# A change to a kernel

A Trainium2 kernel in raw Bass. Each change is traced through the code before it is run; then its result is given, and at the end why.

## The inputs

From the reference program:

~~~python
kernel_name = 'mk_seq_postln_d1_jaxref_r8_8279a6'
~~~

The reference program's inputs, by name, type and shape:

~~~text
L0_attn_hidden_states: float32 [8, 512, 256]
L0_attn_Wq: float32 [256, 256]
L0_attn_Wk: float32 [256, 256]
L0_attn_Wv: float32 [256, 256]
L0_attn_Wo: float32 [256, 256]
L0_attn_Wg1: float32 [8, 256]
L0_attn_Wg2: float32 [256, 8]
L0_attn_o_norm_weight: float32 [8]
L0_ffn_shared_w1: float32 [2, 256, 176]
L0_ffn_shared_b1: float32 [2, 176]
L0_ffn_shared_w2: float32 [2, 176, 256]
L0_ffn_shared_b2: float32 [2, 256]
L0_ffn_routed_w1: float32 [16, 256, 176]
L0_ffn_routed_b1: float32 [16, 176]
L0_ffn_routed_w2: float32 [16, 176, 256]
L0_ffn_routed_b2: float32 [16, 256]
L0_ffn_centroids: float32 [16, 256]
L0_ffn_bias: float32 [16]
~~~

## The kernel

This version passes the check below. Parts that the changes do not touch are left out, as marked.

~~~python
import struct
from contextlib import ExitStack
import concourse.bass as bass
from concourse import mybir
from concourse.alu_op_type import AluOpType as ALU
ACT = mybir.ActivationFunctionType
AX = mybir.AxisListType
F32 = mybir.dt.float32
F16 = mybir.dt.float16
BF16 = mybir.dt.bfloat16
I32 = mybir.dt.int32
P = 128
B, S, D = 8, 512, 256
H, HD = 32, 8
CHUNK, TOPK = 32, 4
NCH = S // CHUNK
NT = S // P
KT = D // P
CPT = P // CHUNK
KORDER = (0, 1, 3, 2)
HG = 4
NG = H // HG
SLOTS = 4
HW = 64
CR = SLOTS * HD
QW = D + D + D + HD
NE, NS, DF, KR = 16, 2, 176, 4
FS, FR = NS * DF, NE * DF
NSH = 3
CHUNKS = [(0, P), (P, P), (2 * P, FS - 2 * P)] + [(FS + P * i, P) for i in range(FR // P)]
NC = len(CHUNKS)
# ... lines 32 to 44 left out
SW = 1280
NU = 5
TU = NG * NU
RING = 2
PAIRS = [n % 2 if n <= 2 * NU else (1, 0, 2)[n % 3] for n in range(TU)]
BACK = [next((k for k in range(1, n + 1) if PAIRS[n - k] == PAIRS[n]), 0) for n in range(TU)]
C_FIRST, C_TOPK, C_MAX, C_LATE = (0, 3), (3, 11), (11, 24), (24, 25)
MAX_STEPS = 1
MU = TU // MAX_STEPS
MC = (C_MAX[1] - C_MAX[0]) // MAX_STEPS
# ... lines 55 to 61 stand in the diff
    return DEALT[u * len(DEALT) // MU:(u + 1) * len(DEALT) // MU]
C_ID, C_COS, C_SIN, C_AVG, C_BM, C_GM, C_ONW, C_RB, C_B1 = 0, 128, 144, 160, 164, 180, 244, 245, 261
C_W = C_B1 + NC
# ... lines 65 to 68 left out
GRING = 4
R_SEL, R_MAX = CR, CR + NCH
UNITS2 = struct.unpack("f", struct.pack("ee", UNIT, UNIT))[0]
FREE = [u for u in range(TU // 2, MU) if all(part != 2 for _, part in dealt(u - 1))][0:2 * NT:2]
# ... lines 73 to 76 left out
def gates_landed(m, c):
    g = m * (NC - NSH) + c - NSH
    return sum(len(gate_pieces(NSH + n % (NC - NSH))) for n in range(g % GRING, g + 1, GRING))
GP = 2 * NE + NS
GT = 64 + GP
def build(nc, xT_d, x_d, wa_d, wg2_d, wo_d, w1_d, w2_d, cent_d, b2_d, cf_d, ch_d, cg_d, out_d, gates_d, rows_d):
    with ExitStack() as ctx:
        def sb(name, shape, dt=F32):
            return ctx.enter_context(nc.sbuf_tensor(name, shape, dt))
        def sem(name):
            return ctx.enter_context(nc.semaphore(name))
        W1 = sb("W1", [P, 2, KT, FS + FR], F16)
        W2 = sb("W2", [P, 2, NC, D], F16)
        WA = sb("WA", [P, KT, QW])
        WO = sb("WO", [P, KT, D])
        CENT = sb("CENT", [P, 2, KT, NE], F16)
        WG2 = sb("WG2", [P, D])
        CF = sb("CF", [P, C_W])
        CH = sb("CH", [P, H_W], F16)
        CG = sb("CG", [P, G_W], BF16)
        xT = sb("xT", [P, KT, S])
        UK = sb("UK", [P, 6144])
        UQ = sb("UQ", [P, HG * SW])
        EK = UK[:, 0:4096].bitcast(F16).rearrange("p (t h w) -> p t h w", t=NT, h=H)
        rot = UK[:, 4096:6144].rearrange("p (t c) -> p t c", t=NT)
        EQ = UQ[:, 0:4096].bitcast(F16).rearrange("p (t h w) -> p t h w", t=NT, h=H)
        PT = (UK[:, 0:HG * SW].rearrange("p (h w) -> p h w", h=HG),
# ... lines 104 to 121 left out
        qf = qET[:, :, :].rearrange("p a s -> p (a s)").bitcast(F32)
        aT = qf[:, 0:1024].rearrange("p (k s) -> p k s", k=KT)
        ropew = qf[:, 1024:3072].rearrange("p (t c) -> p t c", t=NT)
        kz = sb("kz", [P, H // 2, S], F16)
        CM = sb("CM", [P, H, SW // CHUNK])
# ... lines 127 to 136 left out
        x1n = sb("x1n", [P, NT, D])
        x1T = sb("x1T", [P, 2, KT, S], F16)
        er = sb("er", [P, NT, NE])
        CENTF = er[:, 0:KT, :]
# ... lines 141 to 146 left out
        GR = sb("GR", [P, S])
        g1T = sb("g1T", [P, D])[0:ROW_G1 + HD, :]
        gTp = GR[0:GT, 0:S // 2].bitcast(F16)
        B2 = GR[0:GT, S // 2:S // 2 + D // 2].bitcast(F16)
        gF = sb("gF", [NE, S])
        gB = sb("gB", [P, GRING, S])
        hr = sb("hr", [P, 2, S])
        B2F = hr[0:GT, 0, 0:D]
        hp = sb("hp", [P, 2, 2, S], F16)
        PS = ctx.enter_context(nc.psum_tensor("PS", [P, 8, 512], F32))
        PSH = PS[:, :, :].bitcast(F16)
        BK_H, BK_Y, BK_G = (4, 5), 6, 2
        KM = D
# ... lines 160 to 166 left out
        onw = CF[:, C_ONW:C_ONW + 1]
        rbias = CF[:, C_RB:C_RB + NE]
        b1 = CF[:, C_B1:C_B1 + NC]
        identh = CH[:, H_ID:H_ID + P]
        ind = CH[:, H_IND:H_IND + 64].rearrange("p (t n) -> p t n", t=NT)
# ... lines 172 to 184 stand in the diff
        pe_proj = sem("pe_proj")
        pe_v = sem("pe_v")
# ... lines 187 to 241 left out
        s_gB = [sem(f"s_gB{n}") for n in range(GRING)]
# ... lines 243 to 249 left out
        dve_out = sem("dve_out")
# ... lines 251 to 256 left out
        N_CONST, N_SMALL = 4, 5
        @block.sync
        def _(sp):
            sp.sem_inc(s_out, 16)
            sp.dma_start(xT[:, :, :], xT_d[0:1].rearrange("o (k p) s -> p (o k) s", p=P)).then_inc(s_xT, 16)
# ... lines 262 to 278 stand in the diff
                settled_wait(sp, pool_v, (b + 1) * NG + 1)
                sp.dma_start(x[:, :, :], x_d[bass.ds(b, 1)].rearrange("o (t p) d -> p (o t) d", p=P)).then_inc(s_x, 16)
            def store(b):
                settled_wait(sp, dve_out, (b + 1) * NT)
                sp.dma_start(out_d[bass.ds(b, 1)].rearrange("o (t p) d -> p (o t) d", p=P), x1n[:, :, :]).then_inc(s_out, 16)
            def selection_out(b):
                for n in range(2):
                    sp.wait_ge(act_sel, 2 * b + n + 1)
                    sp.dma_start(rows_d[16 * n:16 * n + 16].rearrange("(q h) n s -> (h n) q s", q=2), stage_sel[n]).then_inc(s_sel, 16)
            def bias_rows(b, n):
                pairs = slice(H // 4 * n, H // 4 * (n + 1))
                if n == 0:
                    sp.wait_ge(s_sel, 32 * (b + 1))
                sp.wait_ge(pe_mx, b * TU + TU // 2 * (n + 1) + 1)
                for e in range(2):
                    r = 64 * e + R_SEL
                    sp.dma_start(qET[r:r + NCH, pairs, :], rows_d[HALF * n:HALF * (n + 1)].rearrange("(a e) n s -> e n a s", e=2)[e]
                                 ).then_inc(s_rows[n], 16)
                sp.wait_ge((act_neg, dve_neg)[n], b + 1)
                for e in range(2):
                    r = 64 * e + R_MAX
                    sp.dma_start(qET[r:r + 1, pairs, :], negT[e::2, n, :]).then_inc(s_rows[n], 16)
            def spread_gates(m):
                sp.wait_ge(act_gF, m + 1)
                sp.dma_start(gates_d[m % 2], gF[:, :]).then_inc(s_gd, 16)
                sp.wait_ge(s_gd, 16 * m + 16)
                for c in range(NSH, NC):
                    if m < B - 2 and c == NSH + GRING:
                        sp.wait_ge(pe_g1, m + 2)
# ... lines 308 to 313 left out
                    if g >= GRING:
                        sp.wait_ge(s_gated, g - GRING + 2)
                    for p0, p1, e in gate_pieces(c):
                        sp.dma_start(gB[p0:p1, g % GRING, :], gates_d[m % 2, e:e + 1, :].to_broadcast([p1 - p0, S])
                                     ).then_inc(s_gB[g % GRING], 16)
# ... lines 319 to 324 stand in the diff
            for b in range(1, B):
                spread_gates(b - 1)
# ... lines 327 to 331 left out
            sp.wait_ge(s_out, 16 * B + 16)
        @block.tensor
        def _(pe):
# ... lines 335 to 338 left out
            pe.wait_ge(s_const, 16 * N_CONST)
            def project_v(b, j):
                if j == 0:
                    pe.wait_ge(s_xT, 16 * b + 16)
                for k in range(KT):
                    mm = pe.matmul(PS[:, BK_Y + j // 2, (j % 2) * D:(j % 2 + 1) * D], xT[:, k, j * P:(j + 1) * P],
                                   WA[:, k, 2 * D:3 * D], start=(k == 0), stop=(k == KT - 1))
                if j % 2:
                    mm.then_inc(pe_v, 1)
            def project_qk(b, j):
                for k in range(KT):
                    mm = pe.matmul(PS[:, j, :], xT[:, k, j * P:(j + 1) * P], WA[:, k, 0:2 * D],
                                   start=(k == 0), stop=(k == KT - 1))
# ... lines 352 to 374 left out
            def chunk_gates(b):
                pe.wait_ge(act_qT, (b + 1) * KT)
                pe.wait_ge(dve_kb, (b + 1) * KT)
# ... lines 378 to 383 left out
            def stack(E, bank, g, done):
# ... lines 385 to 388 left out
                mm.then_inc(done, 1)
            def max_unit(g, r, d):
# ... lines 391 to 409 left out
                for a, t, o in tiles:
                    for half in range(2):
                        rows, w = slice(64 * half, 64 * half + 64), P * (t + 1)
                        mm = pe.matmul(PS[:, r + half, o:o + w], qET[rows, a, t * P:(t + 1) * P], kz[rows, a, 0:w],
                                       start=False, stop=True, skip_group_check=True, tile_position=(64 * half, 0))
                mm.then_inc(pe_mx, 1)
            def key_unit(g, r, d):
# ... lines 417 to 420 left out
                elif d < HG:
# ... lines 422 to 424 left out
                for a, t, o in tiles:
                    for half in range(2):
                        rows, w = slice(64 * half, 64 * half + 64), S - P * t
                        mm = pe.matmul(PS[:, r + half, o:o + w], kz[rows, a, t * P:(t + 1) * P], qET[rows, a, t * P:S],
                                       start=True, stop=True, tile_position=(64 * half, 0))
                mm.then_inc(pe_sc, 1)
            def x1_transpose(m):
                pe.wait_ge(dve_ln, (m + 1) * NT)
                for k in range(KT):
                    for j in range(NT):
# ... lines 435 to 440 stand in the diff
                for j in range(NT):
                    for n, (k, a, c) in enumerate((k, a, c) for k in range(KT) for a, c in ((0, 0), (0, 1), (1, 0))):
                        mm = pe.matmul(PS[:, BK_Y, j * NE:(j + 1) * NE], x1T[:, a, k, j * P:(j + 1) * P], CENT[:, c, k, :],
                                       start=(n == 0), stop=(n == 3 * KT - 1))
                mm.then_inc(pe_rt, 1)
            def gate_rows(m):
# ... lines 447 to 450 left out
                for j in range(NT):
                    mm = pe.transpose(PSH[0:GT, BK_Y + 1, j * P:(j + 1) * P],
                                      gsp[:, j].rearrange("p e c -> p (e c)")[:, 0:GT], identh)
                mm.then_inc(pe_gT, 1)
            def open_outputs(m):
                pe.wait_ge(act_gF, m + 1)
                pe.wait_ge(act_gT, m + 1)
                for j in range(NT):
                    pe.matmul(PS[:, BK_Y + j // 2, (j % 2) * D:(j % 2 + 1) * D], gTp[:, j * P:(j + 1) * P], B2,
                              start=(j % 2 == 0), stop=False, skip_group_check=True)
            def hidden_cols(c):
                return CHUNKS[c] if isinstance(c, int) else (FS + (c - NSH) * P, P)
            def up(m, c, part):
                f0, w = hidden_cols(c)
                if part == 0:
                    pe.wait_ge(s_hid, m * NC + c + 1)
                for n in (2 * part, 2 * part + 1):
                    k, (a, e) = n // 3, ((0, 0), (0, 1), (1, 0))[n % 3]
                    mm = pe.matmul(PS[0:w, BK_H[c % 2], :], W1[:, a, k, bass.ds(f0, w)], x1T[:, e, k, :],
                                   start=(n == 0), stop=(n == 5))
                if part == 2:
                    mm.then_inc(pe_h, 1)
            def down(m, c, slot, j):
# ... lines 474 to 476 left out
                for a, e in ((0, 0), (0, 1), (1, 0)):
                    last = isinstance(c, int) and c == NC - 1 and (a, e) == (1, 0)
# ... lines 479 to 483 left out
            def turn(b, m, more):
                if m is not None:
# ... lines 486 to 492 left out
                if m is not None:
                    router(m)
                    for part in range(3):
                        up(m, 0, part)
                chunk_gates(b)
                if m is not None:
                    for part in range(3):
                        up(m, 1, part)
                pe.wait_ge(act_v, 2 * b + 2)
                if m is not None:
                    gate_rows(m)
                rank_rows(b)
                if m is not None:
                    for part in range(3):
                        up(m, 2, part)
                    open_outputs(m)
                    for j in range(NT):
# ... lines 510 to 518 stand in the diff
                    for u in range(2):
                        n = b * NG + i * 2 + u
                        if m is not None:
                            c = i * 2 + C_TOPK[0] + u
                            for part in range(3):
                                up(m, c, part)
# ... lines 525 to 530 left out
                        if m is not None:
                            for j in range(NT):
                                down(m, c - 1, (C_TOPK[0] + u - 1) % 2, j)
                def selection_rows(c, n):
                    pe.wait_ge(dve_sel, b + 1)
                    if m is not None:
# ... lines 537 to 588 left out
                def unit(g, d):
                    n = g * NU + d
                    if n < RING:
                        pe.wait_ge(dve_cm, (b + 1) * TU + n + 1)
                    if BACK[n]:
                        pe.wait_ge(act_p, b * TU + n + 1 + RING - BACK[n])
                    if n == PAIRS.index(2) and m is not None:
                        pe.wait_ge(dve_z, 2 * m + 3)
                    if n == TU // 2:
                        pe.wait_ge(s_rows[1], 64 * (b + 1))
                    key_unit(g, PAIRS[n], d)
# ... lines 600 to 611 left out
                def to_tokens(g):
                    n = b * NG + g
                    pe.wait_ge(dve_o, n + 1 + 1)
                    pe.wait_ge(dve_otok, n + 1)
                    for j in range(NT):
# ... lines 617 to 623 stand in the diff
                        outputs(g - 1, gs - 1, t)
                        if t + 3 < NU:
# ... lines 626 to 631 stand in the diff
                late_down(NC - 3, (2, 3))
                unit(0, 3)
                late_down(NC - 2, (0, 1))
                unit(0, 4)
                late_down(NC - 2, (2, 3))
                unit(1, 0)
                if m is not None:
                    pe.wait_ge(s_hid, (m + 1) * NC + 2)
                outputs(0, 0, 0)
                unit(1, 1)
                late_down(NC - 1, (0, 1))
                unit(1, 2)
                outputs(0, 0, 1)
                unit(1, 3)
# ... lines 646 to 651 stand in the diff
                    for u in range(2):
                        group(i * 2 + 2 + u, 2 + u)
                if more:
# ... lines 655 to 659 left out
                def heads_out(k):
                    pe.wait_ge(act_p, (b + 1) * TU + RING)
                    pe.wait_ge(dve_on, b * (NG // 2) + (k + 1) * NG // 4)
                    if k:
                        pe.wait_ge(act_aT, b * KT + k)
                    for j in range(NT):
                        mm = pe.transpose(PS[:, BK_AT, j * P:(j + 1) * P], eg[:, j, k * P:(k + 1) * P], ident)
# ... lines 667 to 672 stand in the diff
                                       WO[:, k, :], start=(k == 0 and j % 2 == 0), stop=(k == KT - 1), skip_group_check=True)
                        if j % 2 and k == KT - 1:
                            mm.then_inc(pe_att, 1)
# ... lines 676 to 697 left out
            for c in (0, 1):
                for part in range(3):
                    up(m, c, part)
            gate_rows(m)
            open_outputs(m)
            for c in range(2, NC + 2):
                if c < NC:
                    for part in range(3):
                        up(m, c, part)
# ... lines 707 to 709 left out
        def _(act):
            for credit in (act_kz, act_eq):
                act.sem_inc(credit, 1)
# ... lines 713 to 727 stand in the diff
                act.wait_ge(pool_hp, m * NC + c + 1)
                bias = b1[0:w, c:c + 1] if isinstance(c, int) else b1[:, bass.ds(c, 1)]
                nc.scalar.activation(hr[0:w, slot, :], PS[0:w, BK_H[c % 2], :], ACT.Relu, bias=bias).then_inc(s_hid, 1)
            def high(m, c, slot):
# ... lines 732 to 737 left out
                nc.scalar.activation(hp[0:w, slot, 0, :], hr[0:w, slot, :], ACT.Copy).then_inc(s_high, 1)
            def chunks(m, first, last):
                for c in range(first, last):
                    relu(m, c, c % 2)
                    high(m, c, c % 2)
            def x1T_parts(m):
                for k in range(KT):
                    act.wait_ge(pe_x1T, m * KT + k + 1)
                    if k == 0:
                        act.wait_ge(pe_y, m * NC + 2)
                    nc.scalar.activation(x1T[:, 0, k, :], PS[:, 4 + k, :], ACT.Copy).then_inc(act_x1T, 1)
            def route(m):
                act.wait_ge(pe_rt, m + 1)
                nc.scalar.activation(er[:, :, :].rearrange("p t e -> p (t e)"), PS[:, BK_Y, 0:NT * NE], ACT.Exp,
                                     scale=-1.0).then_inc(act_rt, 1)
            def gate_rows(m):
# ... lines 754 to 756 left out
                nc.scalar.activation(gF[:, :], PS[0:NE, BK_Y, :], ACT.Copy).then_inc(act_gF, 1)
                act.wait_ge(pe_gT, m + 1)
                nc.scalar.activation(gTp, PSH[0:GT, BK_Y + 1, 0:S], ACT.Copy).then_inc(act_gT, 1)
            def stack_high(b, first, last):
                for j in range(first, last):
# ... lines 762 to 764 left out
                    for E, c0, s0, step in ((EQ, 0, 0, 1), (EK, D, 0, 2)):
                        src = rot[:, j, c0:c0 + D].rearrange("p (h d) -> p h d", h=H).unsqueeze(2).to_broadcast([P, H, 2, HD])
                        dst = E[:, j, :, 0:CR].rearrange("p h (s d) -> p h s d", s=SLOTS)[:, :, s0:s0 + step + 1:step, :]
                        nc.scalar.activation(dst, src, ACT.Copy).then_inc(act_e, 1)
# ... lines 769 to 779 left out
            def copy_v(b, i):
                act.wait_ge(pe_v, 2 * b + i + 1)
                act.wait_ge(dve_x1, 2 * b + 1)
                nc.scalar.activation(v[:, 2 * i:2 * i + 2, :].rearrange("p t d -> p (t d)"), PS[:, BK_Y + i, :],
                                     ACT.Copy).then_inc(act_v, 1)
            def rank_copy(b):
                act.wait_ge(pe_g1, b + 1)
                nc.scalar.activation(g1T, PS[0:ROW_G1 + HD, BK_G, 0:D], ACT.Copy).then_inc(act_g1, 1)
            def turn(b, m, more):
# ... lines 789 to 792 left out
                for k in range(KT):
                    act.wait_ge(pe_qT, b * KT + k + 1)
                    nc.scalar.activation(qT[:, k, :], PS[:, k, :], ACT.Copy).then_inc(act_qT, 1)
# ... lines 796 to 804 left out
                for i in range(0, NG // 2):
                    for u in range(2):
# ... lines 807 to 811 left out
                        nc.scalar.activation(kz[:, bass.ds(i * 4 + u * 2, 2), :],
                                             PSH[:, 2, :].rearrange("p (a s) -> p a s", a=2), ACT.Copy).then_inc(act_kz, 1)
                        act.wait_ge(pe_eq, n + 1)
                        nc.scalar.activation(qET[:, bass.ds(i * 4 + u * 2, 2), :],
                                             PSH[:, 3, :].rearrange("p (a s) -> p a s", a=2), ACT.Copy).then_inc(act_eq, 1)
                        if m is not None:
                            high(m, c, (C_TOPK[0] + u) % 2)
                def output_gate(bank, i):
                    act.wait_ge(pe_g, 2 * b + i + 1)
                    nc.scalar.activation(eg[:, 2 * i:2 * i + 2, :].rearrange("p t d -> p (t d)"), PS[:, bank, :], ACT.Tanh,
                                         scale=0.5).then_inc(act_eg, 1)
                for u in range(MC):
                    c = C_MAX[0] + u
                    other = BK_H[(c + 1) % 2]
                    if m is not None:
                        relu(m, c, c % 2)
                    if u in AT_SEL:
                        n = AT_SEL.index(u)
                        act.wait_ge(pe_sel, 2 * b + n + 1)
                        nc.scalar.activation(stage_sel[n], PSH[:, other, :].rearrange("p (q s) -> p q s", q=2),
                                             ACT.Copy, scale=-OFF).then_inc(act_sel, 1)
                    if u in AT_GATE:
                        output_gate(other, AT_GATE.index(u))
                    if u == AT_NEG:
                        act.wait_ge(pe_neg, 2 * b + 1)
# ... lines 837 to 842 stand in the diff
                        if d == 0:
                            act.wait_ge(pe_pv, b * NG + g + 1)
                        bank = (0, 2, BK_Y)[PAIRS[g * NU + d]]
                        src = PS[:, bank:bank + 2, :]
                        if d < HG:
                            o = 512 * (d // 2)
                            dst = PT[gs % 2][:, 2 * (d % 2):2 * (d % 2) + 2, o:o + 512]
                        else:
                            dst = PT[gs % 2].rearrange("p (a e) w -> p e a w", e=2)[:, :, :, 1024:SW]
                            src = src.rearrange("p e (a w) -> p e a w", a=2)
                        nc.scalar.activation(dst, src, ACT.Exp, scale=SCALE).then_inc(act_p, 1)
# ... lines 854 to 858 left out
                def heads_copy(k):
                    act.wait_ge(pe_aT, b * KT + k + 1)
                    nc.scalar.activation(aT[:, k, :], PS[:, BK_AT, :], ACT.Copy).then_inc(act_aT, 1)
# ... lines 862 to 866 left out
                if more:
                    stack_high(b + 1, 0, 2)
                    copy_v(b + 1, 0)
                    turned(b + 1, 2)
# ... lines 871 to 883 stand in the diff
            turn(B - 1, B - 2, False)
            m = B - 1
# ... lines 886 to 893 left out
        def _(pool):
            for credit in (pool_v, pool_e):
                pool.sem_inc(credit, 1)
            pool.sem_inc(pool_hp, 2)
            zero = pool.to_reg(0.0)
# ... lines 899 to 905 stand in the diff
                nc.gpsimd.tensor_tensor(hp[0:w, slot, 1, :], hr[0:w, slot, :], hp[0:w, slot, 0, :],
                                        ALU.subtract).then_inc(pool_hp, 1)
            def gated(m, c, slot):
                r = (m * (NC - NSH) + c - NSH) % GRING
                pool.wait_ge(s_gB[r], 16 * gates_landed(m, c))
                pool.wait_ge(s_hid, m * NC + c + 3)
                nc.gpsimd.tensor_tensor(hr[:, slot, :], hr[:, slot, :], gB[:, r, :], ALU.mult).then_inc(s_gated, 1)
            def turn(b, m):
                def stack_low(j, n):
                    E, c0, hi, lo, step = ((EQ, 0, 0, 2, 1), (EK, D, 0, 1, 2))[n]
                    pool.wait_ge(act_e, (b * NT + j) * 2 + n + 1)
                    src = rot[:, j, c0:c0 + D].rearrange("p (h d) -> p h d", h=H).unsqueeze(2).to_broadcast([P, H, 2, HD])
                    e4 = E[:, j, :, 0:CR].rearrange("p h (s d) -> p h s d", s=SLOTS)
                    ins = nc.gpsimd.tensor_tensor(e4[:, :, lo:lo + step + 1:step, :], src,
                                                  e4[:, :, hi:hi + step + 1:step, :], ALU.subtract)
# ... lines 921 to 924 left out
                for j in range(NT):
                    nc.gpsimd.tensor_scalar(EK[:, j, :, CR:CR + NCH], ind[:, j:j + 1, :].to_broadcast([P, H, NCH]),
                                            1.0, 0.0, ALU.mult, ALU.add)
# ... lines 928 to 932 left out
                if m is not None:
# ... lines 934 to 937 left out
                if m is not None:
# ... lines 939 to 942 left out
                if m is not None:
                    for c in range(1, C_FIRST[1]):
                        low(m, c, c % 2)
# ... lines 946 to 951 stand in the diff
                    nc.gpsimd.tensor_scalar(vst[:, gs % 2, :, :, 0:HD], vg, 1.0, 0.0, ALU.mult, ALU.add).then_inc(pool_v, 1)
                def causal(g, gs):
                    for n, t in enumerate(KORDER):
                        if g == 0 and n == 1 and m is not None:
# ... lines 956 to 978 left out
        def _(dve):
# ... lines 980 to 982 left out
            dve.wait_ge(s_const, 16 * N_CONST)
            nc.vector.memset(PS[:, BK_PV, :], 0.0)
            nc.vector.memset(gsp[:, :, :, 2 * NE:GP], 1.0)
            nc.vector.memset(gsp[:, :, :, GP:64], 0.0)
            nc.vector.memset(cbias[:, 1:NT], 1.0)
# ... lines 988 to 999 stand in the diff
            def gated(m, c, slot, split=False):
                r = (m * (NC - NSH) + c - NSH) % GRING
                dve.wait_ge(s_gB[r], 16 * gates_landed(m, c))
                dve.wait_ge(s_hid, m * NC + c + 3)
                nc.vector.tensor_tensor(hr[:, slot, :], hr[:, slot, :], gB[:, r, :], ALU.mult).then_inc(s_gated, 1)
                if split:
                    dve.drain()
                    dve.wait_ge(pe_y, m * NC + c + 1)
                    nc.vector.tensor_copy(hp[:, slot, 0, :], hr[:, slot, :]).then_inc(s_high, 1)
            def inverse_root(n, between=None, home=0):
                a, y, t, w, z = (buf[:, 0:n] for buf in ROOTS[home])
                link(nc.vector.tensor_scalar(y.bitcast(I32), a.bitcast(I32), -0.5, float(ROOT), ALU.mult, ALU.add))
                link(nc.vector.tensor_tensor(t, y, y, ALU.mult))
                link(nc.vector.tensor_tensor(t, t, a, ALU.mult))
                nc.vector.scalar_tensor_tensor(out=w, in0=t, scalar=QUAD[0][0], in1=t, op0=ALU.add, op1=ALU.mult)
                link(nc.vector.scalar_tensor_tensor(out=z, in0=t, scalar=QUAD[1][0], in1=t, op0=ALU.add, op1=ALU.mult))
                if between is not None:
                    between()
                link(nc.vector.scalar_tensor_tensor(out=w, in0=w, scalar=QUAD[0][1], in1=y, op0=ALU.add, op1=ALU.mult))
                link(nc.vector.scalar_tensor_tensor(out=y, in0=z, scalar=QUAD[1][1], in1=w, op0=ALU.add, op1=ALU.mult))
            def statistics(src):
                for j in range(NT):
                    nc.vector.bn_stats(st6[:, j, :], src[:, j, :])
                dve.drain()
                for j in range(NT):
                    nc.vector.bn_aggr(mv[:, j, :], st6[:, j, :])
                dve.drain()
# ... lines 1027 to 1034 stand in the diff
                statistics(src)
                deviation()
                standard(src, dst, done)
            def x1T_parts(m):
                for k in range(KT):
                    dve.wait_ge(act_x1T, m * KT + k + 1)
                    nc.vector.tensor_tensor(x1T[:, 1, k, :], PS[:, 4 + k, :], x1T[:, 0, k, :], ALU.subtract).then_inc(dve_x1T, 1)
            def route(m):
# ... lines 1043 to 1048 left out
                dve.drain()
# ... lines 1050 to 1052 left out
                dve.drain()
                link(nc.vector.scalar_tensor_tensor(out=gat[:, :, :], in0=rrep[:, :, 0:NE], scalar=BIG, in1=sc[:, :, 0:NE],
                                                    op0=ALU.is_gt, op1=ALU.mult))
# ... lines 1056 to 1058 left out
                link(nc.vector.tensor_tensor(gat[:, :, :], gat[:, :, :], gsum[:, :].unsqueeze(2).to_broadcast([P, NT, NE]), ALU.mult))
                twice = gat[:, :, :].unsqueeze(2).to_broadcast([P, NT, 2, NE])
                link(nc.vector.tensor_copy(gsp[:, :, :, 0:NE], twice))
                nc.vector.tensor_tensor(gsp[:, :, :, NE:2 * NE], twice, gsp[:, :, :, 0:NE], ALU.subtract).then_inc(dve_g, 1)
            def residual(m):
                dve.wait_ge(pe_y, (m + 1) * NC + 2)
                for i in range(2):
                    xs = x1n[:, 2 * i:2 * i + 2, :].rearrange("p t d -> p (t d)")
                    nc.vector.scalar_tensor_tensor(out=xs, in0=xs, scalar=2.0, in1=PS[:, BK_Y + i, :],
                                                   op0=ALU.mult, op1=ALU.add).then_inc(dve_z, 1)
            def rope(b, first, last):
                for j in range(first, last):
# ... lines 1071 to 1083 left out
                    dve.drain()
            def block_diagonal(b):
                dve.wait_ge(pe_km, b + 1 + 1)
                for k in range(KT):
                    nc.vector.tensor_tensor(
                        KB[:, k, :].rearrange("p (h n) -> p h n", n=NCH),
                        PS[:, BK_G, KM + k * NCH:KM + (k + 1) * NCH].unsqueeze(1).to_broadcast([P, 16, NCH]),
                        bmask.unsqueeze(2).to_broadcast([P, 16, NCH]), ALU.mult).then_inc(dve_kb, 1)
            def best(b, j, bank, part):
                w = CPT * (j + 1)
                if part == 0:
# ... lines 1095 to 1097 left out
                    dve.drain()
                for h in range(part * H // 2, (part + 1) * H // 2):
                    nc.vector.max(top8[:, h, :], gmask[:, h, 0:w])
            def select(j, part):
# ... lines 1102 to 1105 left out
                if part == 0:
                    dve.drain()
# ... lines 1108 to 1115 left out
                link(nc.vector.tensor_tensor(heads(eq)[:, :, 0], heads(eq)[:, :, 0], need[:, 0, :], ALU.subtract))
                link(nc.vector.tensor_tensor_scan(count, inner[j], eq, 0.0, ALU.mult, ALU.add))
                link(nc.vector.scalar_tensor_tensor(out=eq, in0=count, scalar=0.0, in1=eq, op0=ALU.is_gt, op1=ALU.mult))
                ins = link(nc.vector.tensor_tensor(cbias[:, j, :, 0:w], heads(under), heads(eq), ALU.add))
                if j == NT - 1:
                    ins.then_inc(dve_sel, 1)
            def turn(b, m, more):
# ... lines 1123 to 1139 stand in the diff
                select(1, 1)
                for j, bank in ((2, 0), (3, 1)):
                    best(b, j, bank, 0)
# ... lines 1143 to 1145 left out
                def maxima(j, n):
                    w = CPT * (j + 1)
                    heads = slice(HALF * n, HALF * (n + 1))
                    dve.drain()
                    link(nc.vector.scalar_tensor_tensor(out=rep[:, heads, 0:w], in0=cbias[:, j, heads, 0:w], scalar=-OFF * UNIT,
                                                        in1=CM[:, heads, MOFF[j] // CHUNK:MOFF[j] // CHUNK + w],
                                                        op0=ALU.mult, op1=ALU.add))
                    nc.vector.tensor_reduce(negm[:, j, heads], rep[:, heads, 0:w], AX.X, ALU.max, negate=True).then_inc(dve_bias, 1)
                settled_wait(dve, pe_gate, (b + 1) * 3 + 1)
                for i in range(0, MAX_STEPS):
                    for u in range(MU):
                        dve.wait_ge(pe_mx, b * TU + i * MU + u + 1 + 1)
                        h0, d = (i * (NG // MAX_STEPS) + u // NU) * HG, u % NU
                        src = PS[:, 2 * (u % RING):2 * (u % RING) + 2, :].rearrange("p e (c k) -> p e c k", k=CHUNK)
                        if d < HG:
                            dst = CM[:, bass.ds(h0 + 2 * (d % 2), 2), 16 * (d // 2):16 * (d // 2) + 16]
                        else:
                            dst = CM[:, bass.ds(h0, HG), 32:40].rearrange("p (a e) c -> p e a c", e=2)
                            src = src.rearrange("p e (a c) k -> p e a c k", a=2)
                        nc.vector.tensor_reduce(dst, src, AX.X, ALU.max).then_inc(dve_cm, 1)
                        if u in FREE:
                            maxima(FREE.index(u), 0)
                if m is not None:
# ... lines 1169 to 1174 left out
                    dve.drain()
# ... lines 1176 to 1186 left out
                def two_groups(i, last):
                    w = 2 * HG * HD
                    eg_i = eg[:, :, bass.ds(i * w, w)]
                    keep(i * 2, 0)
# ... lines 1191 to 1198 stand in the diff
                    link(nc.vector.tensor_tensor(sq, otok, otok, ALU.mult))
                    link(nc.vector.tensor_reduce(tok(ms), sq, AX.X, ALU.add))
                    inverse_root(NT * 2 * HG, None if last else lambda: copy_outputs(i * 2 + 2))
                    link(nc.vector.scalar_tensor_tensor(out=sq[:, :, :, 0:HD], in0=otok[:, :, :, 0:HD],
                                                        scalar=0.5 * HD ** 0.5 * LEAD,
                                                        in1=tok(ry).unsqueeze(3).to_broadcast([P, NT, 2 * HG, HD]),
                                                        op0=ALU.mult, op1=ALU.mult))
                    eg_4 = eg_i.rearrange("p t (h d) -> p t h d", d=HD)
                    link(nc.vector.scalar_tensor_tensor(out=eg_4, in0=eg_4, scalar=1.0, in1=sq[:, :, :, 0:HD],
                                                        op0=ALU.add, op1=ALU.mult).then_inc(dve_on, 1))
                if m is not None:
                    residual(m)
                dve.wait_ge(pe_neg, 2 * b + 2)
                nc.vector.tensor_scalar(negT[:, 1, :], PS[0:HALF, BK_H[1], :], 1.0 / UNIT, None, ALU.mult).then_inc(dve_neg, 1)
                copy_outputs(0)
                if m is not None:
                    dve.drain()
                    statistics(x1n)
# ... lines 1217 to 1222 left out
                if m is not None:
                    settled_wait(dve, s_out, 16 * m + 32)
                dve.wait_ge(s_x, 16 * b + 16)
                for i in range(2):
                    dve.wait_ge(pe_att, 2 * b + i + 1)
                    nc.vector.tensor_tensor(x1n[:, 2 * i:2 * i + 2, :].rearrange("p t d -> p (t d)"), PS[:, 4 + i, :],
                                            x[:, 2 * i:2 * i + 2, :].rearrange("p t d -> p (t d)"), ALU.add).then_inc(dve_x1, 1)
# ... lines 1230 to 1238 stand in the diff
            turn(B - 1, B - 2, False)
            m = B - 1
# ... lines 1241 to 1245 left out
            dve.drain()
            layernorm(x1n, x1n, dve_out)
# ... lines 1248 to 1308 left out
~~~

## The check

Each version is built for the chip and then run in the instruction-level simulator with its race detector on. The run must end, and the outputs must be finite and agree with the reference within bounds. A version can fail by a data race, a semaphore race, a deadlock, NaN or inf, wrong values, a read of memory that it has not written, or a refusal by the build. The simulator fills memory that was never written with NaN and refuses most reads of bytes that still belong to an earlier tile.

## Change 1, to the kernel above

~~~diff
--- before.py
+++ after.py
@@ -55,7 +55,7 @@
 DEALT = [(0, 0), (0, 1), (0, 2), (-1, 3)]
 for _c in range(1, MC):
     DEALT += [(_c, 0), (_c - 2, 4), (_c, 1), (_c - 2, 5), (_c, 2), (_c - 2, 6), (_c - 1, 3)]
-DEALT += [(MC, 0), (MC, 1), (MC, 2)]
+DEALT += [(MC, 0)]
 AT_SEL, AT_GATE, AT_NEG = (1, 2), (3, 4), 11
 HALF = H // 2
 def dealt(u):
@@ -172,13 +172,26 @@
         inner = (None,) + tuple(CH[:, H_RST + o:H_RST + o + H * CPT * n] for o, n in ((0, 2), (H * CPT * 2, 3), (H * CPT * 5, 4)))
         identb = CG[:, G_ID:G_ID + P]
         causal_q = CG[:, G_CQ:G_CQ + 2 * P]
+        PW = 512
+        x1Tw = x1T[:, :, :, :].rearrange("p a k s -> p (a k s)").bitcast(F32)
+        x1nw = x1n[:, :, :].rearrange("p t d -> p (t d)")
+        STAGES = [gB[:, n, :] for n in range(GRING)] + [t[:, o:o + PW] for t in (x1Tw, x1nw) for o in (0, PW)]
+        w1_v = w1_d.rearrange("(k p) n -> k p n", p=P)
+        w2_v = w2_d.rearrange("(c p) n -> p c n", p=P)
+        PIECES = [(W1[:, 0, k, o:min(o + PW, FS + FR)], W1[:, 1, k, o:min(o + PW, FS + FR)], w1_v[k][:, o:min(o + PW, FS + FR)])
+                  for k in range(KT) for o in range(0, FS + FR, PW)]
+        PIECES += [tuple(W2[:, a, c:min(c + 2, NC), :].rearrange("p c n -> p (c n)") for a in range(2)) + (w2_v[:, c:min(c + 2, NC)],)
+                   for c in range(0, NC, 2)]
+        NP = len(PIECES)
+        def staged(n):
+            return STAGES[n % len(STAGES)][:, 0:PIECES[n][0].shape[1]]
         s_const = sem("s_const")
         s_small = sem("s_small")
-        s_w = [sem(f"s_w{n}") for n in range(4)]
+        s_w = [sem(f"s_w{n}") for n in range(len(STAGES))]
         s_init = sem("s_init")
         s_one = sem("s_one")
         act_w = sem("act_w")
-        dve_w = sem("dve_w")
+        pool_w = sem("pool_w")
         s_xT = sem("s_xT")
         s_x = sem("s_x")
         s_out = sem("s_out")
@@ -262,17 +275,19 @@
             for dst, src in ((WA[:, :, :], wa_d.rearrange("(k p) n -> p k n", p=P)),
                              (CF[:, :], cf_d), (CH[:, :], ch_d), (CG[:, :], cg_d)):
                 sp.dma_start(dst, src).then_inc(s_const, 16)
-            w1_v = w1_d.rearrange("(k p) n -> k p n", p=P)
-            w2_v = w2_d.rearrange("(c p) n -> p c n", p=P)
-            k0f = kz[:, :, :].rearrange("p a s -> p (a s)").bitcast(F32)
-            sp.dma_start(UK[:, 0:FS + FR], w1_v[0]).then_inc(s_w[0], 16)
-            sp.dma_start(UQ[:, 0:FS + FR], w1_v[1]).then_inc(s_w[1], 16)
             for dst, src in ((WG2[0:HD, :], wg2_d), (WG2[ROW_G1:ROW_G1 + HD, :], wg2_d), (B2F, b2_d),
                              (WO[:, :, :], wo_d.rearrange("(k p) n -> p k n", p=P)),
                              (CENTF[:, :, :], cent_d.rearrange("(k p) n -> p k n", p=P))):
                 sp.dma_start(dst, src).then_inc(s_small, 16)
-            sp.dma_start(qf[:, 0:13 * D].rearrange("p (c n) -> p c n", n=D), w2_v[:, 0:13]).then_inc(s_w[2], 16)
-            sp.dma_start(k0f[:, 0:12 * D].rearrange("p (c n) -> p c n", n=D), w2_v[:, 13:NC]).then_inc(s_w[3], 16)
+            def load_piece(n):
+                if n >= len(STAGES):
+                    sp.wait_ge(pool_w, n - len(STAGES) + 1)
+                dst, src = staged(n), PIECES[n][2]
+                if len(src.shape) == 3:
+                    dst = dst.rearrange("p (c n) -> p c n", n=D)
+                sp.dma_start(dst, src).then_inc(s_w[n % len(STAGES)], 16)
+            for n in range(len(STAGES)):
+                load_piece(n)
             def load_xT(b):
                 sp.dma_start(xT[:, :, :], xT_d[bass.ds(b, 1)].rearrange("o (k p) s -> p (o k) s", p=P)).then_inc(s_xT, 16)
             def load_x(b):
@@ -319,6 +334,8 @@
             sp.wait_ge(pe_g1, 1)
             load_xT(1)
             selection_out(0)
+            for n in range(len(STAGES), NP):
+                load_piece(n)
             bias_rows(0, 0)
             bias_rows(0, 1)
             load_x(0)
@@ -435,6 +452,8 @@
                         mm = pe.transpose(PS[:, 4 + k, j * P:(j + 1) * P], x1n[:, j, k * P:(k + 1) * P], ident)
                     mm.then_inc(pe_x1T, 1)
             def router(m):
+                if m == 0:
+                    pe.wait_ge(pool_w, NP + 2)
                 pe.wait_ge(dve_z, 2 * m + 1)
                 pe.wait_ge(act_x1T, (m + 1) * KT)
                 pe.wait_ge(dve_x1T, (m + 1) * KT)
@@ -510,9 +529,6 @@
                         down(m, 0, 0, j)
                     for j in range(NT):
                         down(m, 1, 1, j)
-                if m is None:
-                    pe.wait_ge(act_w, 6)
-                    pe.wait_ge(dve_w, 7)
                 pe.wait_ge(act_g1, b + 1)
                 settled_wait(pe, dve_gm, b * 3 + 1)
                 for i in range(NG // 2):
@@ -617,7 +633,7 @@
                         mm = pe.transpose(PS[:, BK_OT, j * P:(j + 1) * P], osb[:, j * P:(j + 1) * P], ident)
                     mm.then_inc(pe_oT, 1)
                 def group(g, gs):
-                    for d in range(3):
+                    for d in range(1 if g == 2 else 0, 3):
                         unit(g, d)
                     to_tokens(g - 2)
                     for t in range(NT):
@@ -626,6 +642,8 @@
                             unit(g, t + 3)
                 pe.wait_ge(s_rows[0], 64 * (b + 1))
                 unit(0, 0)
+                for part in (1, 2) if m is not None else ():
+                    up(m, NC - 1, part)
                 unit(0, 1)
                 late_down(NC - 3, (1,))
                 unit(0, 2)
@@ -646,6 +664,7 @@
                 late_down(NC - 1, (2, 3))
                 unit(1, 4)
                 maxima_rows(BK_H[1], 1)
+                unit(2, 0)
                 outputs(0, 0, 2)
                 outputs(0, 0, 3)
                 for i in range(NG // 2 - 1):
@@ -667,6 +686,8 @@
                     mm.then_inc(pe_aT, 1)
                 def project_out(k):
                     pe.wait_ge(act_aT, b * KT + k + 1)
+                    if b == 0:
+                        pe.wait_ge(act_w, NP + 3)
                     pe.wait_ge(dve_otok, (b + 1) * NG + 1)
                     for j in range(NT):
                         mm = pe.matmul(PS[:, 4 + j // 2, (j % 2) * D:(j % 2 + 1) * D], aT[:, k, j * P:(j + 1) * P],
@@ -713,15 +734,14 @@
             act.sem_inc(s_hid, 2)
             act.wait_ge(s_const, 16 * N_CONST)
             nc.scalar.activation(hr[:, 1, 0:1], CF[:, 0:1], ACT.Exp).then_inc(act_p, RING)
-            for n in range(2):
-                act.wait_ge(s_w[n], 16)
-                nc.scalar.activation(W1[:, 0, n, :], (UK, UQ)[n][:, 0:FS + FR], ACT.Copy).then_inc(act_w, 1)
-            def high_w2(n):
-                c0, c1 = ((0, 13), (13, NC))[n]
-                act.wait_ge(s_w[n + 2], 16)
-                src = qf if n == 0 else kz[:, :, :].rearrange("p a s -> p (a s)").bitcast(F32)
-                nc.scalar.activation(W2[:, 0, c0:c1, :].rearrange("p c n -> p (c n)"), src[:, 0:(c1 - c0) * D],
-                                     ACT.Copy).then_inc(act_w, 1)
+            def high_piece(n):
+                act.wait_ge(s_w[n % len(STAGES)], 16 * (n // len(STAGES) + 1))
+                nc.scalar.activation(PIECES[n][0], staged(n), ACT.Copy).then_inc(act_w, 1)
+            def high_small():
+                act.wait_ge(s_small, 16 * N_SMALL)
+                nc.scalar.activation(CENT[:, 0], CENTF[:, :, :], ACT.Copy).then_inc(act_w, 1)
+                nc.scalar.activation(B2, B2F, ACT.Copy).then_inc(act_w, 1)
+                nc.scalar.activation(WO[:, :, :], WO[:, :, :], ACT.Copy, scale=onw).then_inc(act_w, 1)
             def relu(m, c, slot):
                 w = CHUNKS[c][1] if isinstance(c, int) else P
                 act.wait_ge(pe_h, m * NC + c + 1)
@@ -837,6 +857,11 @@
                         nc.scalar.activation(negT[:, 0, :], PS[0:HALF, other, :], ACT.Copy, scale=1.0 / UNIT).then_inc(act_neg, 1)
                     if m is not None:
                         high(m, c, c % 2)
+                    elif u < AT_NEG:
+                        for n in range(NP * u // AT_NEG, NP * (u + 1) // AT_NEG):
+                            high_piece(n)
+                        if u == AT_NEG - 1:
+                            high_small()
                 def probabilities(g, gs):
                     for d in range(NU):
                         act.wait_ge(pe_sc, b * TU + g * NU + d + 1)
@@ -871,13 +896,7 @@
                     turned(b + 1, 3)
             copy_v(0, 0)
             copy_v(0, 1)
-            high_w2(0)
-            act.wait_ge(dve_w, 2)
             stack_high(0, 0, 2)
-            high_w2(1)
-            act.wait_ge(s_small, 16 * N_SMALL)
-            nc.scalar.activation(CENT[:, 0], CENTF[:, :, :], ACT.Copy).then_inc(act_w, 1)
-            nc.scalar.activation(B2, B2F, ACT.Copy).then_inc(act_w, 1)
             turn(0, None, True)
             for b in range(1, B - 1):
                 turn(b, b - 1, True)
@@ -899,7 +918,6 @@
             nc.gpsimd.memset(hp[:, :, :, :], 0.0).then_inc(s_one, 1)
             nc.gpsimd.memset(vst[:, :, :, :, HD:HD + 1], DENOM).then_inc(s_init, 1)
             pool.drain()
-            pool.wait_ge(dve_w, 2)
             def low(m, c, slot):
                 w = CHUNKS[c][1] if isinstance(c, int) else P
                 pool.wait_ge(s_high, m * NC + c + 1)
@@ -946,6 +964,13 @@
                     for c in range(C_TOPK[0], C_MAX[1]):
                         gated(m, c, c % 2)
                         low(m, c, c % 2)
+                if m is None:
+                    for n in range(NP):
+                        pool.wait_ge(act_w, n + 1)
+                        nc.gpsimd.tensor_tensor(PIECES[n][1], staged(n), PIECES[n][0], ALU.subtract).then_inc(pool_w, 1)
+                    pool.wait_ge(act_w, NP + 2)
+                    nc.gpsimd.tensor_tensor(CENT[:, 1], CENTF[:, :, :], CENT[:, 0], ALU.subtract).then_inc(pool_w, 1)
+                    nc.gpsimd.tensor_tensor(B2[64:GT], B2F[64:GT], B2[64:GT], ALU.subtract).then_inc(pool_w, 1)
                 def stage(g, gs):
                     settled_wait(pool, pe_pv, b * NG + g + 1)
                     vg = v[:, :, bass.ds(g * HG * HD, HG * HD)].rearrange("p t (h d) -> p t h d", h=HG)
@@ -988,12 +1013,6 @@
             nc.vector.memset(sc[:, :, NE:TOPW], PAD)
             nc.vector.tensor_scalar(cbias[:, 0], gm_c[:, 0:1, :].to_broadcast([P, H, NCH]), -BIG / 2, None,
                                     ALU.is_lt).then_inc(s_init, 1)
-            def low_w2(n):
-                c0, c1 = ((0, 13), (13, NC))[n]
-                dve.wait_ge(act_w, n + 3)
-                src = qf if n == 0 else kz[:, :, :].rearrange("p a s -> p (a s)").bitcast(F32)
-                nc.vector.tensor_tensor(W2[:, 1, c0:c1, :].rearrange("p c n -> p (c n)"), src[:, 0:(c1 - c0) * D],
-                                        W2[:, 0, c0:c1, :].rearrange("p c n -> p (c n)"), ALU.subtract).then_inc(dve_w, 1)
             def link(ins):
                 dve.drain()
                 return ins
@@ -1027,8 +1046,8 @@
             def deviation():
                 link(nc.vector.tensor_scalar(ROOTS[1][0][:, 0:NT], mv[:, :, 1], 1e-5, LEAD ** -2, ALU.add, ALU.mult))
                 inverse_root(NT, home=1)
-            def standard(src, dst, done):
-                for j in range(NT):
+            def standard(src, dst, done, first=0, last=NT):
+                for j in range(first, last):
                     nc.vector.tensor_scalar(dst[:, j, :], src[:, j, :], mv[:, j, 0:1], ROOTS[1][1][:, j:j + 1],
                                             ALU.subtract, ALU.mult).then_inc(done, 1)
             def layernorm(src, dst, done):
@@ -1123,17 +1142,9 @@
                 rope(b, 2, NT)
                 if m is not None:
                     x1T_parts(m)
-                if m is None:
-                    low_w2(0)
                 block_diagonal(b)
                 if m is not None:
                     route(m)
-                else:
-                    low_w2(1)
-                    dve.wait_ge(act_w, 6)
-                    nc.vector.tensor_tensor(CENT[:, 1], CENTF[:, :, :], CENT[:, 0], ALU.subtract).then_inc(dve_w, 1)
-                    nc.vector.tensor_tensor(B2[64:GT], B2F[64:GT], B2[64:GT], ALU.subtract).then_inc(dve_w, 1)
-                    nc.vector.tensor_scalar(WO[:, :, :], WO[:, :, :], onw, None, ALU.mult).then_inc(dve_w, 1)
                 best(b, 1, 3, 0)
                 best(b, 1, 3, 1)
                 select(1, 0)
@@ -1191,8 +1202,10 @@
                     if m is not None and i == 1:
                         deviation()
                     if m is not None and i == 2:
-                        standard(x1n, x1n, dve_out)
+                        standard(x1n, x1n, dve_out, 0, 2)
                     copy_outputs(i * 2 + 1)
+                    if m is not None and i == 2:
+                        standard(x1n, x1n, dve_out, 2, NT)
                     keep(i * 2 + 1, 1)
                     dve.drain()
                     tok = lambda t: t[:, 0:NT * 2 * HG].rearrange("p (t h) -> p t h", t=NT)
@@ -1230,9 +1243,6 @@
                 dve.drain()
                 layernorm(x1n, x1n, dve_ln)
             rope(0, 0, 2)
-            for n in range(2):
-                dve.wait_ge(act_w, n + 1)
-                nc.vector.tensor_tensor(W1[:, 1, n, :], (UK, UQ)[n][:, 0:FS + FR], W1[:, 0, n, :], ALU.subtract).then_inc(dve_w, 1)
             turn(0, None, True)
             for b in range(1, B - 1):
                 turn(b, b - 1, True)
~~~

### Trace

1. The hunks in order.
 - `DEALT` ends with `(MC, 0)` only; `FREE` depends on its length.
 - New `STAGES` over `gB`, `x1T`, `x1n`; `PIECES`, `staged`; `s_w` grows from 4 to 8; `dve_w` becomes `pool_w`.
 - SP: `load_piece` replaces bulk loads into `UK`, `UQ`, `qf`, `kz`; the remaining loads follow `selection_out(0)`.
 - PE: `router` waits `pool_w`; the old waits on `act_w`, `dve_w` go; `up(m, NC - 1, 1/2)` follows `unit(0, 0)`; `unit(2, 0)` is hoisted; `project_out` waits `act_w`.
 - ACT: `high_piece`, `high_small`; prologue copies go.
 - Pool: piece, `CENT` and `B2` subtractions; one `dve_w` wait goes.
 - DVE: `low_w2` and friends go; `standard` is split in two.

2. Sizes. FS = 352, FR = 2816, so NC = 3 + 22 = 25 and MC = 13. `gB` gives 4 stages of 512 fp32. `x1T` holds 2·2·512 fp16 = 1024 fp32, two stages; `x1n` gives two more. Eight stages. 3168 columns in 512s is 7 pieces (the last 96), twice 14; 25 W2 chunks in pairs is 13 (the last 256 columns). NP = 27. `staged(n)` is cut to the destination's width, and a 3-D source gets `"p (c n) -> p c n"`. Shapes agree at n = 0, 6, 14 and 26. Nothing new is allocated in SBUF.

3. Ring. Piece 8 waits `pool_w` ≥ 1, which is piece 0's subtraction; that waited `act_w` ≥ 1, so both readers of stage 0 are done. Piece 26 (stage 2) waits 19, the subtraction of piece 18. ACT waits `16 * (n // 8 + 1)`: piece 8 on `s_w[0]` at 32, piece 26 on `s_w[2]` at 64. Can two DMAs share a semaphore in flight? No: the previous load of a stage was consumed before the next is issued. The Trainium skill's DMA page warns about just that sharing, and this ring avoids it.

4. Deadlock of SP, ACT, Pool in turn 0? ACT takes pieces 27u//11 to 27(u+1)//11: u=0: 0–1; u=1: 2–3; u=2: 4–6; u=3: 7–8; u=10: 24–26. Piece 8 is first needed at u=3. SP loads it after `selection_out(0)`, which needs `act_sel` = 2, given at u=2 before that step's pieces. Those pieces are among the first eight. Pool's pieces need only `act_w`. SP reaches `bias_rows(0, 0)` after piece 26, which needs ACT up to piece 18 (u=7). `act_neg` comes at u=11, after every piece, and waits on PE, whose printed max units do not wait on `s_rows`. No cycle in the printed lines; some of `max_unit` is left out.

5. Counters. `act_w`: 27 pieces, then CENT 28, B2 29, WO 30. Pool waits 29, then subtracts CENT and B2: `pool_w` reaches 29 = NP + 2. `router(0)` waits 29; `project_out` waits 30 = NP + 3. Both targets are met exactly.

6. First readers of weights. In turn 0 `m` is None, so no `up`, `down` or `router`. In turn 1 `router(0)` precedes `up(m, 0, part)`, `open_outputs` and `down`, so `pool_w` ≥ 29 covers W1, W2, CENT and B2, highs included. WO is first read in `project_out` at b=0 behind `act_w` ≥ 30. The loads have `s_small` ≥ 80 from five DMAs.

7. When are the staging buffers reused? DVE first writes `x1n` at the end of turn 0 after `s_x` ≥ 16; `load_x(0)` waits `pool_v` ≥ 9, whose increments come from `stage` after all pieces in Pool's order. A core starts a Pool instruction only after its share of the previous one, and completion needs all eight cores, so the earlier reads are done. `x1T` is written after `pe_x1T`, after `dve_ln`, after that `x1n`. `gB` is written by `spread_gates(0)` after `act_gF` ≥ 1, after `router(0)`, after `pool_w` ≥ 29. All ordered.

8. Do CENTF (`er`) and B2F (`hr` slot 0) survive until the later copy? `er` is written by `route(0)`, and `hr` slot 0 by a `relu` of turn 1, both after `router(0)`. The early Exp writes `hr[:, 1, 0:1]`, the other slot. Aliases in lines 141 to 146 are left out.

9. Removed staging. `UK`, `UQ`, `qf` and `kz` no longer receive weights. Does any read rely on those bytes as filler? Old W1 covered only words 0–3167 of the 4096 under `EK` and `EQ`, so token tile 3 (words 3072–4095) was mostly uncovered; the code treats all tiles alike and must fill them itself. `kz` and `qET` are copied in full from PSUM. The removed `dve_w` waits guarded only these stagings.

10. Operands. Pool subtraction: fp32 minus fp16 into fp16 in SBUF, the form `low` has. `B2[64:GT]` is partitions 64–97 in place, element for element. WO is scaled in place by ACT Copy with `scale=onw`, a `[P, 1]` operand; the Trainium skill's ScalarE page allows scale as a per-partition pointer. It gives the same product as the removed `tensor_scalar`, and `s_const` covers `CF`.

11. `DEALT` length is 4 + 84 + 1 = 89. Part 2 sits at 43, 50, 57, 64, … . Slices for u−1: 19 [42,44) excluded, 20 [44,46), 21 [46,48), 22 [48,51) excluded, 23, 24, 25 [55,57), 26 [57,60) excluded, 27, 28. The list is 21, 22, 24, 25, 26, 28, 29, … and FREE = 21, 24, 26, 29: four entries, all past unit 19, so heads 0–15 of CM are written when `maxima(j, 0)` reads them. Formerly 21, 24, 27, 30; never later now.

12. Chunk 24. Part 0 stays in the last deal, in bank 4, `start` at n=0. Parts 1 and 2 follow `unit(0, 0)`, which writes banks 0 and 1 and clears nothing in bank 4. ACT's late `negT` read at u=11 uses bank 5. `pe_h` rises at part 2, before `late_down(NC - 1, …)` and the `s_hid` ≥ (m+1)·25+2 wait. `unit(0, 0)` needs `s_rows[0]`, from `act_neg` at chunk 22, not from chunk 24. No cycle.

13. `unit(2, 0)` is n=10: PAIRS 0, BACK 2, wait `act_p` ≥ b·40+11, so units 0–8 are exponentiated, and bank pair 0 was last read for unit 8. Could unit 8 need outputs still queued behind? Unit 9 already waits for unit 7 of the same group before `outputs(0, 0, 2)`; only `d == 0` waits on `pe_pv`. Heads 8–11 are within the rows of `s_rows[0]`. `group(2)` starts at d=1, so units keep their order. n=11, the first with PAIRS 2, keeps its `dve_z` wait.

14. `standard` split: tiles 0–1, `copy_outputs(5)`, tiles 2–3. `dve_out` still rises four times; `mv` and `ROOTS[1]` are not touched by home 0 work. `store` waits for all four.

15. Weighing: no fault is found. The riskiest new access is staging weights in `x1n`, later overwritten by DVE; `settled_wait(sp, pool_v, (b + 1) * NG + 1)` followed by `dve.wait_ge(s_x, 16 * b + 16)` closes it. Unseen aliases of `er` or of the stages, and left-out waits, remain the doubt. The forecast is that the version passes.

Verdict before the run: it passes the check (chance of passing: 82 in 100).

### Result

The version read memory that it had not written, or went out of bounds.

~~~text
RuntimeError: Attempt to read data for sbuf tensor CH (id: 13) accessed memory that's uninitialized
~~~

## Trying a fix

The message says that an instruction read `CH` before its load had landed. `ind` is a view of `CH`, and Pool copies it into `EK[:, j, :, CR:CR + NCH]` in turn 0. PE, ACT and DVE each wait for `s_const`; the printed Pool lines do not. Pool was covered by the removed `pool.wait_ge(dve_w, 2)`, because DVE had waited for all four constant loads. Step 9 took that wait for a guard of staging alone. Pool needs `s_const` at 64, best at the removed wait's place. The same slip likely reaches `WG2`: PE's removed `act_w` wait implied `s_small` at 80, whereas `high_small` now comes at u = 10, after the output gates of u = 3 and 4. PE gets that count too.

~~~diff
--- before.py
+++ after.py
@@ -530,4 +530,6 @@
                     for j in range(NT):
                         down(m, 1, 1, j)
+                if m is None:
+                    pe.wait_ge(s_small, 16 * N_SMALL)
                 pe.wait_ge(act_g1, b + 1)
                 settled_wait(pe, dve_gm, b * 3 + 1)
@@ -919,4 +921,5 @@
             nc.gpsimd.memset(vst[:, :, :, :, HD:HD + 1], DENOM).then_inc(s_init, 1)
             pool.drain()
+            pool.wait_ge(s_const, 16 * N_CONST)
             def low(m, c, slot):
                 w = CHUNKS[c][1] if isinstance(c, int) else P
~~~

Pool now waits for all four constant loads before any read of `ind`, and PE for all five small loads before the gates. SP issues both sets before its first piece and waits for nothing there, so neither wait can close a cycle; the counts are exactly 64 and 80. No space changes. The remaining risk is a second fault that the first hid, such as another order that the removed waits gave to left-out lines. A pass is likely. Chance of passing: 82 in 100.

The patched version failed with a data race.

~~~text
RaceCondition: Serialization hazard (Pool instruction with Q7 core 4 reading SBUF partitions 64-79 then Pool instruction with Q7 core 0 reading SBUF partitions 64-79): the earlier instruction is Pool instruction #49 and engine Pool is only synchronized with Pool instructions through #40 when the current instruction issues; two Q7 cores both reading, or both writing, the same 16 SBUF partitions at the same time can corrupt data and hang the Pool engine (seen on trn2 hardware). Make the Pool engine wait for the earlier instruction's completion before it issues the current one.
Earlier instruction:
I-15372 :  PL TensorTensor wait:S[act_w]>=29 out=[dt.float16@CENT_set+32:[[64, 128], [1, 32]]] in=[dt.float32@er_set:[[64, 128], [1, 32]], dt.float16@CENT_set:[[64, 128], [1, 32]]] op=AluOpType.subtract  update:S[pool_w]++1
Current instruction:
[cut]
~~~

### A second try, on top of the first

The missing read of `CH` no longer shows; the run now stops at a hazard that it hid. The current instruction's text is cut, but the code after the `CENT` subtraction, #49, subtracts `B2[64:GT]`. Q7 cores count from the operand's start partition: core 4 reads partitions 64-79 of the `er` operand for `CENT`, and core 0 reads them for `B2`. Nothing holds the second back; Pool is synchronized only through #40, which by count is piece 18, via the load of piece 26. The change moved both subtractions from DVE to Pool. Pool needs `pool_w` at `NP + 1` between them. The mirrored slip follows: the next full-height Pool instruction gives core 4 those partitions while core 0 may still hold them, so `NP + 2` is needed after `B2`.

~~~diff
--- before.py
+++ after.py
@@ -974,5 +974,7 @@
                     pool.wait_ge(act_w, NP + 2)
                     nc.gpsimd.tensor_tensor(CENT[:, 1], CENTF[:, :, :], CENT[:, 0], ALU.subtract).then_inc(pool_w, 1)
+                    pool.wait_ge(pool_w, NP + 1)
                     nc.gpsimd.tensor_tensor(B2[64:GT], B2F[64:GT], B2[64:GT], ALU.subtract).then_inc(pool_w, 1)
+                    pool.wait_ge(pool_w, NP + 2)
                 def stage(g, gs):
                     settled_wait(pool, pe_pv, b * NG + g + 1)
~~~

Before `B2`, 27 pieces and `CENT` have raised `pool_w` to 28, so the first wait is met only when all of them are complete; the second is met at 29. Pool waits only for its own issued work, so no cycle arises, and no count or space changes. Together they close both edges of the one printed turn 0 instruction that starts at partition 64. A later hidden fault, such as an order lost in left-out lines, is the doubt. Chance of passing: 84 in 100.

The patched version passed the check.

The run confirms both Pool repairs on the simulator; the patched version was not run on a chip. They cure the read of `CH` and the core hazard, giving up overlap between Pool's cores around `B2`. The message shows only the edge between `CENT` and `B2`; the wait after `B2` follows from the same rule and was not tested alone. PE's `s_small` wait rests on a guess at left-out lines, was not tested alone and is not proven. "The one printed turn 0 instruction that starts at partition 64" holds for Pool only: PE's `max_unit` also uses `slice(64 * half, 64 * half + 64)`.

## Why change 1 failed

Two rules decide the case. From the code: a read of a DMA's destination must be ordered after its load. `pool.wait_ge(dve_w, 2)` did that before the change, because DVE raised `dve_w` only after its own `dve.wait_ge(s_const, 16 * N_CONST)`.

Before the change the `CENT` and `B2` subtractions ran on DVE, which has no such cores.

A chip would be exposed to the first fault too: the Trainium skill says engines are unsynchronised and that data has landed only at the full completion count. Stale bytes would become `EK`'s chunk indicators whenever Pool ran first (not run).

The trace in hindsight. Step 9 went wrong: "The removed `dve_w` waits guarded only these stagings." It took the wait's named purpose for its whole effect, and no step visited the `ind` read, which the change does not edit. Step 10's "`s_const` covers `CF`" is true of ACT, where that scaling runs; the same question was not put for Pool and `CH`.

Step 10 also missed the second fault. It has the fact, "`B2[64:GT]` is partitions 64–97 in place, element for element", but checks only the operands and not which cores serve them after the full-height `CENT` subtraction. Step 7's argument holds: each core keeps its own order, and completion needs all eight. That order does not keep core 0 in the `B2` subtraction behind core 4 in the `CENT` subtraction.

Recounted, the numbers hold: NP = 27, `pool_w` target 29, `act_w` target 30, FREE = 21, 24, 26, 29. Step 15's "no fault is found" falls with step 9 and with what step 10 left unchecked; its doubt went to unseen aliases and left-out waits, while both faults stand in printed lines.

To carry over. When a change deletes a cross-engine wait along with the buffer it seemed to guard, trace the semaphore back through its producer's own earlier waits, and check that each later read on the waiting engine, constants included, still has a wait covering its load. When work moves to Pool, compare its start partitions with those of the Pool instructions that may still be running or may follow before it completes.
